# A change to a kernel

A Trainium2 kernel in Tile. Each change is traced through the code before it is run; then its result is given, and at the end why.

## The inputs

From the reference program:

~~~python
kernel_name = 'mk_adj_preln_d4_adj_64_1405c8'
~~~

The reference program's inputs, by name, type and shape:

~~~text
x: float32 [8, 2048, 64]
adj: float32 [2048, 2048]
L0_gnn_embedding: float32 [2048, 16]
L0_gnn_weight: float32 [16, 3, 64, 64]
L0_gnn_bias: float32 [16, 64]
L1_gnn_intervention_value: float32 [1, 64]
L1_gnn_W1: float32 [64, 128]
L1_gnn_b1: float32 [64]
L1_gnn_W2: float32 [64, 64]
L1_gnn_b2: float32 [64]
L2_gnn_w_nl: float32 [64, 2]
L2_gnn_b_nl: float32 [64]
L2_gnn_w_out: float32 [64, 64]
L2_gnn_b_out: float32 [64]
L3_gnn_a: float32 [128, 1]
~~~

## The kernel

This version passes the check below. Parts that the changes do not touch are left out, as marked.

~~~python
from contextlib import ExitStack, nullcontext
import concourse.bass as bass
import concourse.tile as tile
from concourse import mybir
from concourse.masks import make_identity
from concourse._compat import with_exitstack
F32 = mybir.dt.float32
F32R = mybir.dt.float32r
BF16 = mybir.dt.bfloat16
I32 = mybir.dt.int32
U8 = mybir.dt.uint8
U16 = mybir.dt.uint16
# ... lines 13 to 20 left out
def kernel_body(tc: tile.TileContext, *args):
    nc = tc.nc
    with tc.tile_pool(name="flagp", bufs=1) as flagp:
# ... lines 24 to 31 left out
        self._nc, self.on = tc.nc, ()
# ... lines 33 to 51 left out
def uniform_path(
# ... lines 53 to 68 left out
    b_out: bass.AP,
    a: bass.AP,
    out: bass.AP,
):
    nc = InOrder(tc)
    P = 128
    B, N, C = x.shape
    NP = B // 2
    NCH = N // P
    NB = N // 512
    D, K = weight.shape[0], weight.shape[1]
    DG = 512 // C
    G2 = 2 * NCH
    dram = ctx.enter_context(tc.tile_pool(name="dram", bufs=1, space=bass.MemoryType.DRAM))
    pro, prx = ExitStack(), ExitStack()
    psums = [pro.enter_context(tc.tile_pool(name="psump", bufs=1, space=bass.MemoryType.PSUM))]
    consts = ctx.enter_context(tc.tile_pool(name="consts", bufs=1))
    adjp = ctx.enter_context(tc.tile_pool(name="adjp", bufs=1))
    small = ctx.enter_context(tc.tile_pool(name="small", bufs=2))
# ... lines 88 to 94 stand in the diff
        return BT[:, m] if m < KEEP else BTs[m - KEEP]
    def btf(m):
        return BT.bitcast(F32)[:, m] if m < KEEP else BTs[m - KEEP].bitcast(F32)
    xs = [dram.tile([P, NCH, 2 * C], F32, name=f"xs{p}") for p in range(NP)]
    hs = [dram.tile([P, NCH, 2 * C], F32, name=f"hs{p}") for p in range(NP)]
    crowD = dram.tile([1, N], F32, name="crowD")
# ... lines 101 to 108 stand in the diff
    ] for layer in range(2)]
    def bank(tag, name):
        return psums[-1].tile([P, 512], F32, tag=tag, name=name)
    def keep_warm(tag, times):
        warm = bank(tag, "warm")
        for _ in range(times):
            nc.tensor.matmul(warm[:, :P], ones, ones, start=True, stop=True)
    def block(tag, name, bufs):
        return work.tile([P, 4, 2 * C], F32, tag=tag, name=name, bufs=bufs)
    ident = consts.tile([P, P], F32, name="ident")
    nc.gpsimd.memset(ident, 0.0)
    order = [nc.gpsimd.affine_select(
        out=ident, in_=ident, compare_op=ALU.not_equal, fill=1.0, base=0,
        pattern=[[-1, P]], channel_multiplier=1,
# ... lines 123 to 128 stand in the diff
        return slice(4 * nb, 4 * nb + 4)
    def rows_of(a, m):
        return a.rearrange("(b p t) n -> b t p n", p=P, t=4)[m // 4, m % 4]
# ... lines 132 to 137 left out
    def load_x(layer, p, nb, queue=nc.sync):
        acc = block("acc", f"acc_{layer}_{p}_{nb}", 2)
        fill_x(acc, layer, p, nb, queue)
        return acc
    def fill_x(acc, layer, p, nb, queue=nc.sync):
        if layer == 0:
            return queue.dma_start(runs(acc), runs_of(x, p, nb))
        return queue.dma_start(acc, xs[p][:, part(nb), :])
    def load_h(p, nb, name, pool):
        t = pool.tile([P, 4, 2 * C], F32, tag="hb", name=f"hb_{name}", bufs=hbufs[-1])
        nc.sync.dma_start(t, hs[p][:, part(nb), :])
        return t
# ... lines 150 to 162 left out
    def load_planes(layer, p, nb, pool):
        t = pool.tile([P, 512], F32, tag="hb", name=f"pt_{layer}_{p}_{nb}", bufs=hbufs[-1])
        pt = bits(t).rearrange("f (s n) -> f s n", s=2)
# ... lines 166 to 178 left out
    def load_crow(nb, name, tag="crow"):
        t = work.tile([P, 512], F32, tag=tag, name=f"crow_{name}", bufs=2)
        nc.sync.dma_start(t, crowD[:, nb * 512:(nb + 1) * 512].to_broadcast([P, 512]))
        return t
# ... lines 183 to 188 left out
    pending, later = [], []
    powers, firsts, variances, scales = [], [], [], []
    squares, lows, stored, products = [], [], [], []
    ahead = []
    def norm_stages(xt, name, done, out_):
        z = block("z", f"z_{name}", 3)
        g = groups(z)
        mean = small.tile([P, 8], F32, name="mean")
        nc.vector.tensor_reduce(each(mean), nodes(xt), axis=AX.X, op=ALU.add)
        for e in range(2):
            firsts.append(nc.vector.scalar_tensor_tensor(
                split(z)[:, :, e], each(mean)[:, :, e, None].to_broadcast([P, 4, C]), -1.0 / C,
                nodes(xt)[:, :, e], op0=ALU.mult, op1=ALU.add
            ))
        sq = block("sq", f"sq_{name}", 1)
        squares.append(nc.scalar.activation(sq, z, AF.Square))
        yield
        var = small.tile([P, 8], F32, name="var", bufs=3)
        nc.vector.tensor_reduce(var, groups(sq), axis=AX.X, op=ALU.add)
        variances.append(
            nc.vector.tensor_scalar(var, var, 1.0 / C, EPS, op0=ALU.mult, op1=ALU.add)
        )
        rstd = small.tile([P, 8], F32, name="rstd", bufs=3)
        powers.append(nc.gpsimd.tensor_tensor(rstd, var, mhalf, op=ALU.pow))
        yield
        h = z if out_ is None else out_
        scales.append(nc.vector.scalar_tensor_tensor(
            groups(h), g, 0.0, rstd[:, :, None].to_broadcast([P, 8, C]), op0=ALU.max, op1=ALU.mult
        ))
        done(h)
        yield
    def norm_relu(xt, name, done, out_=None):
        n = norm_stages(xt, name, done, out_)
        next(n)
        pending.append([n, 2])
    def go_on():
        with tc.issue_after(ahead.pop().ins) if ahead else nullcontext():
            for e in list(pending):
                next(e[0])
                e[1] -= 1
                if e[1] == 0:
                    pending.remove(e)
        if lastp:
            split_next()
        ahead.clear()
        if later:
            later.pop(0)()
    def all_done():
        while pending:
            go_on()
    copies, joined = [], []
    lastp = []
    hbufs = [2]
    def halves(src, name, pool=None, later=None):
        pool, bufs = (mids[-1], 6) if pool is None else (pool, 4)
        Hq = pool.tile([P, 4, 2 * C], F32R, tag="H", name=f"H_{name}", bufs=bufs)
        Lq = pool.tile([P, 4, 2 * C], F32R, tag="L", name=f"L_{name}", bufs=bufs)
        Hv, Lv = (split(a) if len(src.shape) == 4 else a for a in (Hq, Lq))
        copies.append(nc.scalar.copy(Hv, src))
        def rest():
            lows.append(nc.vector.tensor_tensor(Lv, src, Hv.bitcast(F32), op=ALU.subtract))
        rest() if later is None else later.append(rest)
        return Hq, Lq
    def scaled(ps, out, crow):
        crow, to = (a.rearrange("p (t q) -> p t q", t=4) for a in (crow, out))
# ... lines 254 to 258 left out
    def product(hl, nb, name, out, crow, fill={}, tag="mm"):
        ps = bank(tag, f"bv_{name}")
        chunks(ps, hl, nb, range(NCH), fill)
        return scaled(ps, out, crow)
    def chunks(ps, hl, nb, ms, fill={}):
        for m in ms:
            for i in range(2):
                nc.tensor.matmul(
                    ps, hl[m // 4][i][:, m % 4, :], bt(m)[:, nb * 512:(nb + 1) * 512],
                    start=(m == 0 and i == 0), stop=(m == NCH - 1 and i == 1),
                )
            if m in fill:
                fill[m]()
    def transposed(src, name):
        pt = psums[-1].tile([P, 4, P], F32, tag="tr", name=f"pt_{name}")
        for t in range(4):
            nc.tensor.transpose(pt[:, t, :], src(t), ident)
        return pt
    def to_feat(h, out, name):
        pt = transposed(lambda t: h[:, t, :], name)
        nc.scalar.copy(out, pt.rearrange("p t n -> p (t n)"))
# ... lines 280 to 282 left out
    def term(k, name):
        if k == 1:
            return l0t.tile([P, 512], F32, tag="t1", name=name, bufs=4)
        return l0f.tile([P, 512], F32, tag="tf", name=name, bufs=3)
    def t_rows(k, p, nb):
# ... lines 288 to 303 stand in the diff
    prox = prx.enter_context(tc.tile_pool(name="prox", bufs=1))
    emb = consts.tile([P, NCH, D], F32, name="emb")
    norm_order = tuple((p, nb) for nb in range(NB) for p in range(2))
    x01, x0s, loads = [], [], []
    def load_x01(queue):
        p, nb = norm_order[len(x01)]
        nm = f"x_{p}_{nb}"
        if p == 1:
            t = term(1, nm).rearrange("p (j f) -> p j f", j=4)
        else:
            t = block("acc" if nb < 2 else "crow", nm, 2)
# ... lines 315 to 318 left out
    cols = consts.tile([P, NCH, 1], F32, name="cols")
# ... lines 320 to 342 left out
    def sign(m):
        def half(hf):
            part_ = slice(hf * (N // 2), (hf + 1) * (N // 2))
            signs.append(nc.scalar.activation(bt(m)[:, part_], btf(m)[:, part_], AF.Sign))
        for hf in range(2):
            behind_a(lambda: half(hf), signs)
    crows = []
    def make_crow(nb):
        pg = transposed(lambda t: cols[:, 4 * nb + t, :].to_broadcast([P, P]), f"c_{nb}")
        tag = "crow" if nb < 2 else "acc"
        crow = work.tile([P, 512], F32, tag=tag, name=f"crow_{nb}", bufs=2)
# ... lines 354 to 399 left out
    def back(src, p, nb):
        pt = transposed(lambda t: src[:, t * P:(t + 1) * P], f"t1_{p}_{nb}")
        return halves(pt, f"t1_{p}_{nb}")
# ... lines 403 to 412 left out
    def stage(k, i):
        p, nb = norm_order[k]
# ... lines 415 to 422 left out
        if i == 1:
            behind_v(lambda: next(norms[k]))
        else:
            behind_a(lambda: behind_v(lambda: next(norms[k])), (squares, None, copies)[i])
# ... lines 427 to 434 left out
    def step(p, m, banks):
        for i in range(2):
            for nb, ps in enumerate(banks):
                last = nc.tensor.matmul(
                    ps, hls[p][m // 4][i][:, m % 4, :], bt(m)[:, nb * 512:(nb + 1) * 512],
                    start=(m == 0 and i == 0), stop=(m == NCH - 1 and i == 1),
# ... lines 441 to 447 stand in the diff
    pool_loads(order[0], (
        (row, 0), (row, 1), (xb, 2), (row, 2), (row, 3), (xb, 3), (row, 4),
# ... lines 450 to 455 left out
    behind_a(lambda: signs.append(nc.scalar.activation(
        bt(0)[:, :N // 2], btf(0)[:, :N // 2], AF.Sign
    )), signs)
    stage(0, 2)
    behind_v(lambda: signs.append(nc.vector.tensor_scalar(
        bt(0)[:, N // 2:], btf(0)[:, N // 2:], 0.0, None, op0=ALU.is_gt
# ... lines 462 to 508 left out
    t1T, hl1 = [], []
    for nb in range(NB):
# ... lines 511 to 518 left out
    for nb in range(3):
        to_TD(banks[1][nb], nb)
    nm = "0_1_3a"
    tx = work.tile([P, 512], F32, tag="z", name=f"t1T_{nm}", bufs=3)
    ps = bank("b1", f"bv_{nm}")
    for m in range(NCH):
        if m in (2, 7, 12):
            go_back(1 + m // 5)
        for i in range(2):
            nc.tensor.matmul(
                ps, hls[1][m // 4][i][:, m % 4, :], bt(m)[:, 3 * 512:],
                start=(m == 0 and i == 0), stop=(m == NCH - 1 and i == 1),
            )
    scaled(ps, tx, crows[3])
    store_t(1, 1, 3, tx)
    ahead.clear()
# ... lines 535 to 537 left out
    psums.append(tip.enter_context(tc.tile_pool(
        name="psumt", bufs=2, space=bass.MemoryType.PSUM, reuse_waits="tile"
    )))
# ... lines 541 to 547 stand in the diff
            t.rearrange("p (b c) -> p b c", b=2),
            bass.AP(tensor=src.tensor, offset=src.offset, ap=[[0, P], [0, 2], [1, C]]),
        )
    def col(src, width, name, t=None):
        t = consts.tile([P, width], F32, name=name) if t is None else t
        for hf in range(2):
            nc.sync.dma_start(t[hf * C:(hf + 1) * C, :], src)
        return t
    b2r = consts.tile([P, C], F32, name="b2r")
    nc.sync.dma_start(b2r, b2[None, :].to_broadcast([P, C]))
    b1c = consts.tile([P, 1], F32, name="b1c")
    b1s = consts.tile([P, 1], F32, name="b1s")
    def make_weights():
        col(b1[:, None], 1, "b1c", b1c)
        b2c = col(b2[:, None], 1, "b2c")
# ... lines 563 to 576 stand in the diff
        ps = psums[-1].tile([P, 4, P], F32, tag="tr", name="wP")
        b2b, bnb = b2c.to_broadcast([P, P]), bnl.to_broadcast([P, P])
# ... lines 579 to 594 stand in the diff
    w1e = consts.tile([P, P], F32, name="w1e")
    ivt = consts.tile([P, 1], F32, name="ivt")
    def feat(i, name):
        if i == 0:
            return term(1, name)
        return lastp[0].tile([P, 512], F32, tag="fm", name=name, bufs=4)
    two = (slice(0, C), slice(C, P))
    mapped = []
    def back_two(fTs, wmat, name):
        ps = psums[-1].tile([P, 2, 512], F32, tag="big", name=f"bn_{name}")
        for i, fT in enumerate(fTs):
            for t in range(4):
                for hf in range(2):
                    for bb in range(2):
                        at = t * P + hf * C
                        mapped.append(nc.tensor.matmul(
                            ps[two[hf], bb, (4 * i + t) * C:(4 * i + t + 1) * C],
                            fT[two[bb], at:at + C], wmat[two[bb], two[bb]],
# ... lines 613 to 616 left out
        ps = bank("mm", f"bn_{name}").rearrange("p (t f) -> p t f", t=4)
# ... lines 618 to 623 left out
    def begin_next(n, q):
# ... lines 625 to 627 left out
        nm = f"{layer}_{p}_{q}"
        hl, gT = ops.setdefault(n, ([], []))
# ... lines 630 to 632 left out
        pt = turned.pop(q) if q in turned else load_planes(1, p, q, lastp[0])
# ... lines 634 to 637 left out
    def first_operand(q):
        hl, gT = ops[0]
        hl.append(halves(back_whole(gT[q], w1e, f"u_{q}"), f"u_{q}"))
    def halve_two(n, q):
        if n < NP:
            hl, gT = ops[n]
            ps = back_two(gT[q:q + 2], w1e, f"u_{n}_{q}")
            for i in range(2):
                hl.append(halves(ps[:, 4 * i:4 * i + 4], f"u_{n}_{q + i}"))
    def rows4(r, times=4):
        return r.rearrange("p (b c) -> p b c", b=2)[:, None].to_broadcast([P, times, 2, C])
    def store_h(z, p, nb):
        nc.gpsimd.dma_start(hs[p][:, part(nb), :], z)
    def keep(p, nb, acc, name, more, store=store_h):
        norm_relu(acc, name, lambda z: store(z, p, nb))
        nc.gpsimd.tensor_tensor(nodes(acc), nodes(acc), more, op=ALU.add)
        kept.append(nc.gpsimd.dma_start(xs[p][:, part(nb), :], acc))
    t0s = []
    def restage(p, q):
        h = block("z", f"h_{p}_{q}", 3)
        nc.sync.dma_start(h, hs[p][:, part(q), :])
        t0s.append((h, p, q))
    def turn_t0():
        if t0s:
# ... lines 662 to 671 stand in the diff
    def make_emb(nb):
        if nb == 0:
            for hf in range(2):
                nc.vector.tensor_reduce(
# ... lines 676 to 737 stand in the diff
        bn = work.tile([P, 4, C], F32, tag="bn", name=f"bn_{p}_{nb}", bufs=1)
        nc.sync.dma_start(bn, biasD[:, part(nb), :])
        yt = block("z", f"yt_{p}_{nb}", 3)
# ... lines 741 to 746 left out
        x1s.append((p, nb, acc, yt, bn))
    def x1_add(to=None):
        p, nb, acc, yt, bn = x1s.pop(0)
        nc.vector.tensor_tensor(acc, acc, yt, op=ALU.add)
        nc.vector.tensor_tensor(
            nodes(acc), nodes(acc), bn[:, :, None, :].to_broadcast([P, 4, 2, C]), op=ALU.add
        )
# ... lines 754 to 830 stand in the diff
    psg = pgs.enter_context(tc.tile_pool(
        name="psumg", bufs=2, space=bass.MemoryType.PSUM, reuse_waits="tile"
    ))
    psl = pls.enter_context(tc.tile_pool(
        name="psuml", bufs=1, space=bass.MemoryType.PSUM, reuse_waits="tile"
# ... lines 836 to 842 stand in the diff
            for nb, ps in enumerate(lasts):
                multiply(
                    ps, hl[m // 4][i][:, m % 4, :], bt(m)[:, (nb + 1) * 512:(nb + 2) * 512],
                    start=(m == order_l[0] and i == 0), stop=(m == order_l[-1] and i == 1),
                )
    for m in order_l[:NCH - KEEP]:
        last_step(m)
    l0s.close()
    l0r.close()
# ... lines 852 to 868 stand in the diff
        for hf in range(2):
            nc.sync.dma_start(t2s[g % 2][two[hf]], TD[:, 2, :, cs].rearrange("b i n -> i b n"))
    gens, moved, pys = [], {}, []
    def gen_tile(g, i, h):
        pool = psg if not pys or len(gens) % 3 < 2 else psums[-1]
        tag = "gen" if pool is psg else "genx"
        gens.append(pool.tile([P, 2, 512], F32, tag=tag, name=f"gen_{g}_{i}_{h}"))
        return gens[-1]
# ... lines 877 to 905 stand in the diff
        store_t(2, 3, nb, t)
    ahead.clear()
    pls.close()
    hlp.close()
    mids.pop()
    hbufs.append(1)
# ... lines 912 to 915 left out
    typ = typs.enter_context(tc.tile_pool(name="typ", bufs=1, reuse_waits="tile"))
    pys.append(ExitStack())
    psums.append(pys[0].enter_context(tc.tile_pool(
        name="psumy", bufs=1, space=bass.MemoryType.PSUM, reuse_waits="tile"
    )))
# ... lines 921 to 940 stand in the diff
            yps[g, T] = psums[-1].tile([P, 2, 512], F32, tag="yb", name=f"yb_{g}_{T}")
        u = 2 * T
        if i == 3 * T:
            apply_k(g, u, 1)
            apply_k(g, u + 1, 1)
        else:
# ... lines 947 to 953 stand in the diff
                    ys[:, hf, 2 * T:2 * T + 2, :].rearrange("p s f -> p (s f)"), yp[:, hf]
                )
            if T == 1:
                nb, t = divmod(g, 4)
                yr = ys.rearrange("(x j) h u f -> j x h u f", j=4)
                yd = yD[nb][:, :, :, t].rearrange("t b (j h u) c -> j (t b) h u c", h=2, j=4)
                for j in range(4):
                    nc.gpsimd.dma_start(yd[j], yr[j][:, :, :, j * C:(j + 1) * C])
    def beside(g, at):
        if at == 0:
            split_next()
            go_on()
        elif x1s:
            x1_add()
        else:
            go_on()
        q = g // 4 - 1
        if g % 4 == 2 and q >= 0:
            if at == 0:
                turned[q] = load_planes(1, 0, q, typ)
            else:
                begin_next(0, q)
    def load_again(tag, count):
        t = wp.tile([P, count, N], F32R, tag=tag, name=f"BT_{tag}")
        for i in range(count):
            m = KEEP + len(BTs)
            BTs.append(t[:, i])
            nc.gpsimd.dma_start(bt(m), rows_of(MD, m))
    for g in range(NCH):
# ... lines 983 to 993 left out
            x1_load(0, g // 4)
        if g % 2 and g // 2 < KEEP:
# ... lines 996 to 1003 stand in the diff
    wps.close()
    l0.close()
    pys.pop().close()
    psums.pop()
    pgs.close()
    psums.append(ctx.enter_context(tc.tile_pool(
        name="psum", bufs=2, space=bass.MemoryType.PSUM, reuse_waits="tile"
    )))
    mids.append(ctx.enter_context(tc.tile_pool(name="hlq", bufs=1, reuse_waits="tile")))
    w1vT, w1eT, w2T, wos, w1v2, w1e2, r1e, rbo = (wl[:, i, :] for i in range(8))
# ... lines 1014 to 1019 stand in the diff
    while splits:
# ... lines 1021 to 1025 left out
    def test_load():
        if len(tested) == NCH * NB:
            return
        i, q = divmod(len(tested), NB)
        rows, part_ = slice(i * P, (i + 1) * P), slice(q * 512, (q + 1) * 512)
        st = lastp[0].tile([P, 512], F32, name="st", bufs=3)
        nc.sync.dma_start(st, adj[rows, part_])
        mt = lastp[0].tile([P, 512], BF16, name="mt", bufs=3)
        nc.sync.dma_start(mt, MD[part_, rows], transpose=True)
        tested.append((st, mt))
    def test(k):
        i, q = divmod(k, NB)
        st, mt = tested[k]
# ... lines 1039 to 1055 left out
    def step1(n, p, st, hl, gT):
        last = st == 2
        nm = f"1_{p}_{st}"
# ... lines 1059 to 1073 left out
        def finish_two(nb, ps):
            if not last:
                nc.vector.tensor_tensor(ps, ps, rows4(r1e, 8), op=ALU.add)
            for i in range(2):
                pn = ps[:, 4 * i:4 * i + 4]
# ... lines 1079 to 1108 left out
        fill = {}
        if st == 0:
            fill = {4: lambda: begin_next(n, 3)}
# ... lines 1112 to 1134 left out
        fill = {}
        if last and n + 1 < NP:
            fill = {5: lambda: begin_next(n + 1, 0), 11: lambda: begin_next(n + 1, 1)}
# ... lines 1138 to 1145 left out
        fill = {}
        if last and n + 1 < NP:
            fill = {6: lambda: begin_next(n + 1, 2), 9: lambda: halve_two(n + 1, 0)}
        elif last:
            fill = {
# ... lines 1151 to 1165 left out
    def first_step(hl, gT, crow_of, g_new, hl_new, nm, map_two, maps_two, finish_two, scale, add):
        two_ = [psums[-1].tile([P, 2, 512], F32, tag="big", name=f"bv2_{i}") for i in range(2)]
        sums = [two_[nb // 2][:, nb % 2] for nb in range(NB)]
        def crow(nb):
# ... lines 1170 to 1179 left out
        for nb in range(NB):
# ... lines 1181 to 1192 left out
        nc.on = ()
# ... lines 1194 to 1201 left out
    def layer1(n, p):
        hl, gT = ops[n]
        for st in range(3):
            hl, gT = step1(n, p, st, hl, gT)
# ... lines 1206 to 1212 left out
    def finish2(g, count=1):
        pn = back_two(es[g:g + count], wos, f"2_{g}")
# ... lines 1215 to 1229 left out
        p, nb = divmod(g, NB)
# ... lines 1231 to 1262 left out
        for nb in range(NB):
# ... lines 1264 to 1274 left out
        hl, _ = ops[n]
# ... lines 1276 to 1286 left out
        for nb in range(NB):
# ... lines 1288 to 1305 left out
            e = lastp[0].tile([P, 512], F32, tag="st", name=f"e_{nm}", bufs=3)
# ... lines 1307 to 1314 left out
    for _ in range(3):
# ... lines 1316 to 1341 left out
):
    nc = tc.nc
    P = 128
    B, N, C = x.shape
    NP = B // 2
    NCH = N // P
    NB = N // 512
    D, K = weight.shape[0], weight.shape[1]
    DG = 512 // C
    G2 = 2 * NCH
    consts = ctx.enter_context(tc.tile_pool(name="g_consts", bufs=1))
    adjp = ctx.enter_context(tc.tile_pool(name="g_adjp", bufs=1))
    work = ctx.enter_context(tc.tile_pool(name="g_work", bufs=2))
    small = ctx.enter_context(tc.tile_pool(name="g_small", bufs=2))
    dram = ctx.enter_context(tc.tile_pool(name="g_dram", bufs=1, space=bass.MemoryType.DRAM))
# ... lines 1357 to 1360 left out
        return work.tile([P, NCH, 2 * C], F32, tag="nm", name=name)
    def feat_tile(name):
        return work.tile([P, N], F32, tag="fm", name=name)
    def blk(tag, name, parts=P):
        return work.tile([parts, 512], F32, tag=tag, name=name)
    def bank(tag, name):
        return psum.tile([P, 512], F32, tag=tag, name=name)
# ... lines 1368 to 1373 left out
    def load_x(layer, p):
        xt = work.tile([P, NCH, 2 * C], F32, tag="x", name=f"x_{layer}_{p}")
        if layer == 0:
            for bb in range(2):
                nc.sync.dma_start(
                    xt[:, :, bb * C:(bb + 1) * C], x[2 * p + bb].rearrange("(j p) c -> p j c", p=P)
                )
        else:
            nc.sync.dma_start(xt, xs[p])
        return xt
# ... lines 1384 to 1395 left out
    def norm_relu(xt, name, pad=0):
        if pad:
            h = work.tile([P, NCH, 2, C + pad], F32, tag="nm", name=f"h_{name}")
            hg = h.rearrange("p j b c -> p (j b) c")[:, :, :C]
        else:
            h = node_tile(f"h_{name}")
            hg = groups(h)
        mean = small.tile([P, G2], F32, name="mean")
        nc.vector.tensor_reduce(mean, groups(xt), axis=AX.X, op=ALU.add)
        nc.vector.tensor_scalar(mean, mean, 1.0 / C, None, op0=ALU.mult)
        nc.vector.tensor_tensor(hg, groups(xt), spread(mean, C), op=ALU.subtract)
        var = small.tile([P, G2], F32, name="var")
        for q in range(4):
            sq = blk("blkb", f"sq_{name}_{q}")
            nc.scalar.activation(sq.rearrange("p (g c) -> p g c", c=C), hg[:, 8 * q:8 * q + 8, :], AF.Square)
            nc.vector.tensor_reduce(
                var[:, 8 * q:8 * q + 8], sq.rearrange("p (g c) -> p g c", c=C), axis=AX.X, op=ALU.add
            )
        nc.vector.tensor_scalar(var, var, 1.0 / C, EPS, op0=ALU.mult, op1=ALU.add)
        rstd = small.tile([P, G2], F32, name="rstd")
        nc.gpsimd.tensor_tensor(rstd, var, mhalf, op=ALU.pow)
        nc.vector.scalar_tensor_tensor(
            hg, hg, 0.0, spread(rstd, C), op0=ALU.max, op1=ALU.mult
        )
        return h
    def adj_mm(v, nb, name):
        ps = bank("mm", f"av_{name}_{nb}")
# ... lines 1423 to 1427 left out
        for nb in range(NB):
# ... lines 1429 to 1458 left out
        for hf in range(2):
# ... lines 1460 to 1480 left out
    def two_halves(src, width, name, pool=None):
        t = (pool or consts).tile([P, width], F32, name=name)
        for hf in range(2):
            nc.sync.dma_start(t[hf * C:(hf + 1) * C, :], src)
        return t
    def row(src, reps, name, pool=None):
# ... lines 1487 to 1489 left out
    def block_diag_T(src, name, pool=None):
        st = blk("blka", f"st_{name}", C)
        for hf in range(2):
            nc.sync.dma_start(st[:, hf * C:(hf + 1) * C], src)
        ps = bank("tr", f"ps_{name}")
# ... lines 1495 to 1497 left out
        for hf in range(2):
# ... lines 1499 to 1509 left out
        for hf in range(2):
# ... lines 1511 to 1517 left out
        ps = bank("tr", "ps_r1e")
# ... lines 1519 to 1524 left out
        ps = bank("tr", "ps_b1s")
# ... lines 1526 to 1529 left out
        ivt = consts.tile([1, 2 * C], F32, name="ivt")
        for hf in range(2):
# ... lines 1532 to 1545 left out
        nm = f"0_{p}"
        t1T = feat_tile(f"t1T_{p}")
        t1 = node_tile(f"t1_{p}")
        for nb in range(NB):
# ... lines 1550 to 1568 left out
        for nb in range(NB):
# ... lines 1570 to 1595 left out
        ps = psum.tile([P, 4, 2 * C], F32, tag="big", name=f"bn_{name}")
# ... lines 1597 to 1605 left out
        steps = 3
# ... lines 1607 to 1609 left out
        for nb in range(NB):
# ... lines 1611 to 1645 left out
        for nb in range(NB):
# ... lines 1647 to 1655 left out
        for nb in range(NB):
# ... lines 1657 to 1680 left out
        S = l3p.tile([P, 2], F32, name="S", bufs=1)
# ... lines 1682 to 1687 left out
        E = l3p.tile([P, NCH, 2], F32, name="E")
# ... lines 1689 to 1692 left out
        nc.scalar.activation(E, s2, AF.Exp, bias=qe_col)
# ... lines 1694 to 1699 left out
        nc.vector.tensor_tensor(hg, hg, spread(Ef, C), op=ALU.mult)
# ... lines 1701 to 1769 left out
    nxt = {}
    nxt["x"] = x_next
    nxt["h"] = norm_relu(x_next, "0_0")
    for n in range(4 * NP):
# ... lines 1774 to 1777 left out
        if layer == 3 and p == 0:
            l3p = l3.enter_context(tc.tile_pool(name="g_l3p", bufs=2))
            ones = l3p.tile([P, P], F32, name="ones", bufs=1)
# ... lines 1781 to 1784 left out
        xt, h, sc = nxt["x"], nxt["h"], nxt.get("sc")
# ... lines 1786 to 1816 left out
    arrays, args = {}, []
# ... lines 1818 to 1821 left out
    for i, (shape, dtype) in enumerate(_OUTS):
# ... lines 1823 to 1829 left out
~~~

## The check

Each version is built for the chip and then run in the instruction-level simulator with its race detector on. The run must end, and the outputs must be finite and agree with the reference within bounds. A version can fail by a data race, a semaphore race, a deadlock, NaN or inf, wrong values, a read of memory that it has not written, or a refusal by the build. The simulator fills memory that was never written with NaN and refuses most reads of bytes that still belong to an earlier tile. Tile gives a tile its slot at its first write; tiles of one tag take their slots in the order in which the code first writes them, while other ready work may be reordered; a deadlock over slots is found when the kernel is built.

## Change 1, to the kernel above

~~~diff
--- before.py
+++ after.py
@@ -88,7 +88,7 @@
     work = ctx.enter_context(tc.tile_pool(name="work", bufs=2))
     rights, mids = [ExitStack()], []
     adjh = rights[0].enter_context(tc.tile_pool(name="adjh", bufs=1, side="right"))
-    KEEP = 4
+    KEEP = 3
     BT = adjp.tile([P, KEEP, N], F32R, name="BT")
     BTs = [adjh.tile([P, N], F32R, name=f"BT_{m}") for m in range(KEEP, NCH)]
     def bt(m):
@@ -101,8 +101,8 @@
     biasD = dram.tile([P, NCH, C], F32, name="biasD")
     TD = dram.tile([B, K, C, N], F32, name="TD")
     yD = [dram.tile([4, B, 32, 4, C], F32, name=f"yD{nb}") for nb in range(NB)]
-    embD = dram.tile([P, NCH, P + C], F32, name="embD")
-    wgD = dram.tile([P, D, 2 * P], F32, name="wgD")
+    embD = dram.tile([P, NCH, P], F32, name="embD")
+    wgD = dram.tile([2 * D, 4, K * D * C], F32, name="wgD")
     MD = dram.tile([N, N], BF16, name="MD")
     hp = [[
         dram.tile([NB, 2, P, 512], U16, name=f"hp{layer}_{p}") for p in range(NP)
@@ -123,6 +123,8 @@
     )]
     ones = consts.tile([P, P], F32, name="ones")
     nc.vector.memset(ones, 1.0)
+    onesr = bt(NCH - 1)[:, :P]
+    nc.vector.tensor_copy(onesr, ones)
     mhalf = consts.tile([P, 8], F32, name="mhalf")
     nc.gpsimd.memset(mhalf, -0.5)
     def part(nb):
@@ -288,16 +290,12 @@
         return TD[2 * p:2 * p + 2, k, :, nb * 512:(nb + 1) * 512]
     def store_t(k, p, nb, t):
         (nc.gpsimd if k else nc.scalar).dma_start(t_rows(k, p, nb), t)
-    def norm_0(p, nb, also=None, xt=None):
+    def norm_0(p, nb, also, xt):
         def done(z):
-            if also is not None:
-                also(z)
-            stored.append(
-                (nc.gpsimd if xt is None else nc.scalar).dma_start(hs[p][:, part(nb), :], z)
-            )
-        if xt is not None:
-            return norm_stages(xt, f"0_{p}_{nb}", done, None)
-        norm_relu(x0s.pop(0), f"0_{p}_{nb}", done)
+            also(z)
+            if p < 2:
+                stored.append(nc.scalar.dma_start(hs[p][:, part(nb), :], z))
+        return norm_stages(xt, f"0_{p}_{nb}", done, None)
     hlp = ExitStack()
     mids.append(hlp.enter_context(tc.tile_pool(name="hlp", bufs=1)))
     chain, kept = [], []
@@ -441,7 +439,20 @@
                 )
         return last
     banks = [[bank(f"b{4 * p + nb}", f"bv_{p}_{nb}a") for nb in range(4 - p)] for p in range(2)]
-    keep_warm("tr", 34)
+    keep_warm("tr", 14)
+    side = [bank(f"b{i}", f"side_{i}") for i in range(4)]
+    def beside_ones(rows, width, times):
+        for i in range(times):
+            r = i % (P // rows)
+            nc.tensor.matmul(
+                side[r][:, :width], onesr[rows * r:rows * r + rows],
+                onesr[rows * r:rows * r + rows, :width], start=True, stop=True,
+            )
+    beside_ones(64, P, 32)
+    beside_ones(P, P, 8)
+    beside_ones(64, C, 16)
+    beside_ones(32, P, 16)
+    keep_warm("tr", 8)
     for _ in range(2):
         load_x01(nc.sync)
     row, dia, xb = load_adj, load_dg, lambda k: load_x01(nc.gpsimd)
@@ -541,7 +552,6 @@
     l0s, l0r = ExitStack(), ExitStack()
     l0f = l0s.enter_context(tc.tile_pool(name="l0f", bufs=1))
     l0q = l0r.enter_context(tc.tile_pool(name="l0q", bufs=1, side="right"))
-    wgs = l0q.tile([P, D, 2 * P], F32, name="wgs")
     wD = dram.tile([P, 8, P], F32, name="wD")
     def fill_row(t, src):
         nc.sync.dma_start(
@@ -563,14 +573,16 @@
         bnl = col(b_nl[:, None], 1, "bnl")
         wn = col(w_nl, 2, "wnl")
         ws = consts.tile([P, 1], F32, name="wsum")
-        raw = block("z", "wz0", 3)
+        raw, tr = (block("acc", f"wz{i}", 2) for i in range(2))
         nc.gpsimd.memset(raw, 0.0)
+        row = work.tile([P, P], F32, tag="bn", name="row_o", bufs=1)
+        fill_row(row, b_out)
+        col(iv.rearrange("o c -> c o"), 1, "ivt", ivt)
         for i, w in enumerate((w1[:, :C], w1[:, C:], w2, w_out)):
             for hf in range(2):
                 hs_ = slice(hf * C, (hf + 1) * C)
                 nc.sync.dma_start(raw[hs_, i, hs_], w)
         yield
-        tr, pr = (block("z", f"wz{i}", 3) for i in (1, 2))
         nc.vector.tensor_copy(tr, transposed(lambda t: raw[:, t, :], "wT"))
         nc.vector.tensor_copy(w1e, tr[:, 1])
         yield
@@ -579,16 +591,15 @@
         pairs = ((raw[:, 2], tr[:, 0]), (raw[:, 2], tr[:, 1]), (b2b, tr[:, 1]), (bnb, tr[:, 3]))
         for i, (lhsT, rhs) in enumerate(pairs):
             nc.tensor.matmul(ps[:, i, :], lhsT, rhs, start=True, stop=True)
+        pr = term(0, "wz2").rearrange("p (i n) -> p i n", i=4)
         nc.vector.tensor_copy(pr, ps)
         p1 = bank("tr", "wb1s")
         nc.tensor.matmul(p1[:, :1], tr[:, 0], b2c, start=True, stop=True)
         nc.vector.tensor_tensor(b1s, p1[:, :1], b1c, op=ALU.add)
-        fill_row(raw[:, 0, :], b_out)
-        nc.vector.tensor_tensor(pr[:, 3, :], pr[:, 3, :], raw[:, 0, :], op=ALU.add)
+        nc.vector.tensor_tensor(pr[:, 3, :], pr[:, 3, :], row, op=ALU.add)
         nc.vector.tensor_scalar(wn, wn, INV_SQRT2, None, op0=ALU.mult)
         nc.vector.tensor_tensor(ws, wn[:, 0:1], wn[:, 1:2], op=ALU.add)
         nc.vector.tensor_scalar(tr[:, 3, :], tr[:, 3, :], ws, None, op0=ALU.mult)
-        col(iv.rearrange("o c -> c o"), 1, "ivt", ivt)
         nc.gpsimd.dma_start(wD[:, 0:4], tr)
         nc.gpsimd.dma_start(wD[:, 4:8], pr)
         yield
@@ -662,10 +673,10 @@
             h, p, nb = t0s.pop(0)
             t0T = to_feat(h, term(0, f"t0T_{p}_{nb}"), f"t0_{p}_{nb}")
             store_t(0, p, nb, t0T)
-    rows_ = [consts.tile([P, 1], F32, name=f"rows_{hf}") for hf in range(2)]
+    rows_ = [consts.tile([P, 1], F32, name=f"rows_{hf}") for hf in range(3)]
     e4s = []
     def repeat_emb(nb):
-        e4 = block("z", f"e4_{nb}", 3).rearrange("p t (r d) -> p t r d", r=8)
+        e4 = block("sq", f"e4_{nb}", 1).rearrange("p t (r d) -> p t r d", r=8)
         for r in range(8):
             nc.gpsimd.tensor_copy(e4[:, :, r], emb[:, part(nb), :])
         e4s.append(e4)
@@ -676,62 +687,65 @@
                     rows_[hf], ident.rearrange("p (r h d) -> p h r d", h=2, d=D)[:, hf],
                     axis=AX.XY, op=ALU.add,
                 )
+            nc.vector.tensor_tensor(rows_[2], rows_[0], rows_[1], op=ALU.subtract)
         e4 = e4s.pop(0)
-        et = term(0, f"et_{nb}").rearrange("p (t n) -> p t n", t=4)
         pt = transposed(lambda t: e4[:, t].rearrange("p r d -> p (r d)"), f"e_{nb}")
-        nc.scalar.copy(et, pt)
-        nc.scalar.dma_start(embD[:, part(nb), :P], et)
-        e2 = term(0, f"e2_{nb}")[:, :4 * C].rearrange("p (t j n) -> p (t j) n", t=4, j=4)
-        ev = et.rearrange("p t (j h n) -> p h (t j) n", j=4, h=2)
-        nc.vector.tensor_scalar(e2, ev[:, 0], rows_[0], None, op0=ALU.mult)
-        nc.vector.scalar_tensor_tensor(e2, ev[:, 1], rows_[1], e2, op0=ALU.mult, op1=ALU.add)
-        nc.gpsimd.dma_start(embD[:, part(nb), P:], e2.rearrange("p (t j) n -> p t (j n)", t=4))
+        eh = l0f.tile([P, 512], F32R, tag="tf", name=f"eh_{nb}", bufs=3)
+        el = term(0, f"el_{nb}")
+        parts(el, eh, pt.rearrange("p t n -> p (t n)"))
+        nc.gpsimd.dma_start(embD[:, part(nb), :], el.rearrange("p (t n) -> p t n", t=4))
+    def parts(out, high, src):
+        nc.scalar.copy(high, src)
+        nc.vector.tensor_scalar(out, src, rows_[1], None, op0=ALU.mult)
+        nc.vector.scalar_tensor_tensor(
+            out, high.bitcast(F32), rows_[2], out, op0=ALU.mult, op1=ALU.add
+        )
     def make_wg():
-        wr = []
+        wr = {}
         for k, tag in ((2, "acc"), (0, "acc"), (1, "sq")):
-            wr.append(work.tile([P, 512], F32, tag=tag, name=f"wr_{k}", bufs=1 + (tag == "acc")))
+            wr[k] = work.tile([P, 512], F32, tag=tag, name=f"wr_{k}", bufs=1 + (tag == "acc"))
             nc.sync.dma_start(
-                wr[-1], weight[:, k].rearrange("d (g i) o -> d g (i o)", g=8)
+                wr[k], weight[:, k].rearrange("d (g i) o -> d g (i o)", g=8)
             )
         pick = work.tile([P, 8, 2, D], F32, tag="bn", name="pick", bufs=1)
         for up in range(2):
             nc.vector.tensor_copy(pick[:, :, up], ident.rearrange("p (d g) -> p g d", g=8))
         yield
-        for k, t in zip((2, 0, 1), wr):
+        nc.vector.tensor_tensor(wr[0], wr[0], wr[2], op=ALU.subtract)
+        nc.vector.tensor_scalar(wr[2], wr[2], 2.0, None, op0=ALU.mult)
+        for k in (2, 0, 1):
             ps = psums[-1].tile([P, 2, 512], F32, tag="wt", name=f"wt_{k}")
-            rows = t.rearrange("p (i o) -> p i o", i=8)
+            if k == 2:
+                rows = wr[k].rearrange("p (i u r o) -> p r i u o", u=2, r=4, o=8)
+            else:
+                rows = wr[k].rearrange("p (i r o) -> p r i o", r=4, o=D)
             for g in range(8):
                 for r in range(4):
                     nc.tensor.matmul(
                         ps[32 * r:32 * r + 32, g // 4, (g % 4) * P:(g % 4 + 1) * P],
-                        pick[:, g].rearrange("p u d -> p (u d)"), rows[:, :, D * r:D * r + D],
+                        pick[:, g].rearrange("p u d -> p (u d)"), rows[:, r],
                         start=(g % 4 == 0), stop=(g % 4 == 3),
                     )
-            pv = ps.rearrange("p a f -> p (a f)").rearrange("p (q o) -> p o q", o=D)
-            to = [wgs[:, :, q * C:(q + 1) * C] for q in range(4)]
+            pv = ps.rearrange("p a f -> p (a f)")
+            if k != 1:
+                st = l0q.tile([P, D, 1 + (k < 2), C], F32, tag=f"wst{k}", name=f"wst_{k}")
+            hq = l0q.tile([P, D, C], F32R, tag="whq", name=f"whq_{k}")
             if k == 2:
-                for q, hf in ((2, 0), (3, 1)):
-                    nc.vector.tensor_scalar(
-                        to[q], pv, rows_[hf], 2.0, op0=ALU.mult, op1=ALU.mult
+                for u in range(2):
+                    parts(
+                        st.rearrange("p (j u) z i -> p u j (z i)", u=2)[:, u],
+                        hq.rearrange("p (j u) i -> p u j i", u=2)[:, u],
+                        pv.rearrange("p (i u j) -> p u j i", u=2, j=8)[:, u],
                     )
             else:
-                nc.vector.tensor_scalar(to[k], pv, rows_[0], None, op0=ALU.mult)
-            if k == 0:
-                nc.vector.scalar_tensor_tensor(
-                    to[0], to[2], -0.5, to[0], op0=ALU.mult, op1=ALU.add
-                )
+                parts(st[:, :, k], hq, pv.rearrange("p (i o) -> p o i", o=D))
+            if k:
+                f0 = (k - 1) * 2 * D * C
+                for r in range(4):
+                    sv = st[32 * r:32 * r + 32].rearrange("p o k i -> p (o k i)")
+                    nc.sync.dma_start(wgD[:, r, f0:f0 + sv.shape[1]], sv)
             yield
-        nc.gpsimd.dma_start(wgD, wgs)
-        yield
     wg_steps = make_wg()
-    def source(kind, p, q):
-        if kind == "b":
-            t = l0q.tile([P, 512], F32, tag="hb", name=f"t1b_{q}", bufs=hbufs[-1])
-            nc.sync.dma_start(t, t_rows(1, p, q))
-            return lambda: back(t, p, q)
-        h = load_h(p, q, f"0_{p}_{q}", l0q)
-        t0s.append((h, p, q))
-        return lambda: halves(h, f"0_{p}_{q}")
     x1s = []
     def x1_load(p, nb):
         acc = load_x(0, p, nb)
@@ -754,77 +768,86 @@
         keep(p, nb, acc, f"1_{p}_{nb}", b2r[:, None, None].to_broadcast([P, 4, 2, C]),
              lambda z, p, nb: to(z) if to else splits.append(lambda: store_planes(z, 1, p, nb)))
     steps = make_weights()
-    rounds = [("b", 0), ("b", 1), ("a", 2), ("b", 2), ("a", 3), ("b", 3)]
-    hl, rows_c, t1T_0 = hl1, [], t1T
+    rounds = [("b", 0), ("a", 2), ("b", 1), ("b", 2), ("a", 3), ("b", 3)]
+    crows_t = crows[:2] + [l0q.tile([P, 512], F32, name=f"cr_{nb}") for nb in (2, 3)]
+    for nb in (2, 3):
+        nc.gpsimd.tensor_copy(crows_t[nb], crows[nb])
+    hl_of = {("b", 0): hl1, **{key: [] for key in rounds[1:]}}
+    zs_t, t1b, t1_of, acts = {}, {}, {}, {}
+    def at(i, m, f, *args):
+        acts.setdefault((i, m), []).append(lambda: f(*args))
     def load_ahead(i):
-        rows_c.append(load_crow(i % 4, f"0_{i}"))
-        if i < 8:
-            x0s.append(load_x(0, 2 + i // 4, i % 4))
-        if i // 4 in (2, 4):
-            restage(i // 8 - 1, i % 4)
+        b, q = divmod(i, 4)
+        if b in (0, 3):
+            x0s.append(load_x(0, 2 if b == 0 else 3, q))
+        elif b == 1:
+            t1b[q] = work.tile([P, 512], F32, tag="z", name=f"t1b_{q}", bufs=3)
+            nc.sync.dma_start(t1b[q], t_rows(1, 1, q))
+        if b in (2, 4):
+            restage(b // 2 - 1, q)
+    def half(p, q):
+        z = zs_t[p, q]
+        hl_of["a", p].append(halves(z, f"0_{p}_{q}"))
+        t0s.append((z, p, q))
+    def turn(p, q):
+        hl_of["b", p].append(back(t1b[q] if p == 1 else t1_of[p, q], p, q))
+    def store_chunk(m):
+        nc.gpsimd.dma_start(rows_of(MD, m), btf(m))
+    for p, b in ((2, 0), (3, 12)):
+        for q, (i, m) in enumerate(((b + 1, 5), (b + 2, 5), (b + 3, 9), (b + 4, 2))):
+            at(i, m, half, p, q)
+    for p, places in (
+        (1, ((5, 8), (6, 8), (7, 5), (7, 10))), (2, ((9, 8), (10, 8), (11, 5), (11, 10))),
+        (3, ((17, 8), (18, 8), (19, 8), (20, 4))),
+    ):
+        for q, place in enumerate(places):
+            at(*place, turn, p, q)
+    for i in (1, 2, 3, 4, 8, 9, 10, 11, 13, 14, 15, 16, 17, 18, 19, 20):
+        at(i, 12, turn_t0)
+    at(16, 14, turn_t0)
+    for q in range(NB):
+        at(3 + q, NCH, repeat_emb, q)
+        at(4 + q, 6 if q == 0 else 3, make_emb, q)
+        at(q, NCH, store_t, 1, 0, q, t1T[q])
+    at(4, -1, next, steps)
+    at(6, 6, next, steps)
+    at(6, 13, next, steps)
+    at(8, -1, next, wg_steps)
+    for i, m in ((9, 4), (10, 4), (11, 2)):
+        at(i, m, next, wg_steps)
+    for k, m in enumerate(range(KEEP, NCH)):
+        at(5 + k, NCH, store_chunk, m)
+    def act(i, m):
+        for f in acts.pop((i, m), ()):
+            f()
     load_ahead(0)
     nc.on = ("tensor", "vector", "scalar", "gpsimd", "sync")
     for n, (kind, p) in enumerate(rounds):
-        after = rounds[n + 1] if n + 1 < len(rounds) else None
         own = kind == "a"
-        nxt, srcs, t1T = [], {}, []
-        for nb in range(NB if after else 1):
+        for nb in range(NB if n + 1 < len(rounds) else 1):
             i = 4 * n + nb
             nm = f"0_{p}_{nb}{kind}"
-            crow = rows_c.pop(0)
-            waiting = len(t0s)
-            load_ahead(i + 1)
-            if after and not own:
-                srcs[nb] = source(*after, nb)
-            if i < 8:
-                norm_0(2 + i // 4, nb)
-            if i < 4:
-                repeat_emb(i)
-            elif i == 8:
-                next(wg_steps)
-            elif i == 12:
-                next(steps)
-            fill = {}
-            if 0 < i < 5:
-                fill[4] = lambda i=i: make_emb(i - 1)
-            elif i == 14:
-                fill[3] = fill[14] = lambda: next(steps)
-            elif 9 <= i < 12:
-                fill[4] = lambda: next(wg_steps)
-            def make(q, src):
-                return lambda: nxt.append(src[q]())
-            def turn(q, tiles, p):
-                return lambda: nxt.append(back(tiles[q], p, q))
-            if own and nb > 0:
-                fill[8] = turn(nb - 1, t1T, p)
-            elif after and not own:
-                if nb in (1, 2):
-                    fill[8] = make(nb - 1, srcs)
-                elif nb == 3:
-                    fill[6] = make(2, srcs)
-                    fill[10] = make(3, srcs)
-            if kind == "b" and nb == 0 and n and rounds[n - 1][0] == "a":
-                fill[4] = late
-            if waiting:
-                fill[12] = turn_t0
-            t = product(hl, nb, nm, term(1 if own else 2, f"t{2 - own}T_{nm}"), crow, fill=fill)
+            fill = {m: (lambda m=m: act(i, m)) for j, m in list(acts) if j == i and 0 <= m < NCH}
+            if n in (0, 3):
+                pn = 2 if n == 0 else 3
+                norm = norm_0(pn, nb, lambda z, key=(pn, nb): zs_t.update({key: z}), x0s.pop(0))
+                next(norm)
+                for m in (3, 7):
+                    fill[m] = lambda f=fill.get(m, lambda: None): (next(norm), f())
+            if i < 20:
+                load_ahead(i + 1)
+            act(i, -1)
+            t = product(
+                hl_of[kind, p], nb, nm, term(1 if own else 2, f"t{2 - own}T_{nm}"), crows_t[nb],
+                fill=fill,
+            )
             store_t(1 if own else 2, p, nb, t)
             if own:
-                t1T.append(t)
-            if i == 12:
-                next(wg_steps)
-            go_on()
-            go_on()
-            if i < NB:
-                store_t(1, 0, i, t1T_0[i])
-            elif 8 <= i < 8 + NCH - KEEP:
-                nc.gpsimd.dma_start(rows_of(MD, i - 8 + KEEP), btf(i - 8 + KEEP))
-        if own:
-            def late(nxt=nxt, t1T=t1T, p=p):
-                nxt.append(back(t1T[3], p, 3))
-        if after:
-            hl = nxt
-    all_done()
+                t1_of[p, nb] = t
+            act(i, NCH)
+    assert not acts and not t0s and not pending
+    hl = hl_of["b", 3]
+    ahead.clear()
     tip.close()
     psums.pop()
     pgs, pls = ExitStack(), ExitStack()
@@ -836,7 +859,7 @@
     ))
     multiply = nc.tensor.matmul
     lasts = [psl.tile([P, 512], F32, tag=f"l{nb}", name=f"bv_3_{nb}c") for nb in range(1, NB)]
-    crow_l = rows_c + [load_crow(2, "l_2"), load_crow(3, "l_3", "acc")]
+    crow_l = [crows_t[1], load_crow(2, "l_2"), load_crow(3, "l_3", "acc")]
     order_l = tuple(range(KEEP, NCH)) + tuple(range(KEEP))
     def last_step(m):
         for i in range(2):
@@ -852,17 +875,22 @@
     rights.pop().close()
     wps = ExitStack()
     wp = ctx.enter_context(tc.tile_pool(name="wp", bufs=1, side="right", reuse_waits="tile"))
-    wg = wp.tile([P, D, 2 * P], F32, tag="A", name="wg")
+    wg = wp.tile([P, 2, K * D * C], F32R, tag="A", name="wg")
     w1s = [wp.tile([P, P, C], F32, tag="BC"[i], name=f"w1_{i}") for i in range(2)]
-    w2 = wp.tile([P, C, C], F32, tag="D", name="w2")
-    nc.sync.dma_start(wg, wgD)
+    w2 = wp.tile([P, P, C // 2], F32, tag="D", name="w2")
     typ0 = wps.enter_context(tc.tile_pool(name="typ0", bufs=1, side="right", reuse_waits="tile"))
     tts = [typ0.tile([P, B, P], F32, name="tt_0")]
     t2s = [typ0.tile([P, B, P], F32, name="t2_0")]
     es_ = {}
     def load_e(g):
-        es_[g] = typ0.tile([P, P + C], F32, tag="E", name=f"E_{g}", bufs=2)
-        nc.sync.dma_start(es_[g], embD[:, g])
+        es_[g] = typ0.tile([P, P], F32R, tag="E", name=f"E_{g}", bufs=3)
+        nc.gpsimd.dma_start(es_[g], embD[:, g])
+    def load_wg():
+        for i in range(8):
+            rho, c = divmod(i, 4)
+            nc.gpsimd.dma_start(
+                wg[D * i:D * i + D], wgD[D * (c // 2):D * (c // 2) + D, 2 * rho:2 * rho + 2]
+            )
     def load_group(g):
         cs = slice(g * P, (g + 1) * P)
         nc.sync.dma_start(tts[g % 2], TD[:, :2, :, cs].rearrange("b k i n -> (k i) b n"))
@@ -877,29 +905,30 @@
     def make_w(g, i):
         e = es_[g]
         ps = [gen_tile(g, i, h) for h in range(2)]
-        if i < 4:
-            w, per, at = w1s[g % 2], 4, 4 * i
-            wide, row, cols_ = P, e[:, :P], slice(0, P)
-        else:
-            w, per, at = w2, 8, 8 * (i - 4)
-            wide, row, cols_ = C, e[:, P:], slice(P, 2 * P)
-        for o in range(per):
-            for r in range(4):
-                rs = slice(32 * r, 32 * r + 32)
+        k2 = i > 3
+        n0 = 8 * (i - 4 if k2 else i)
+        for o in range(8):
+            q, n = divmod(n0 + o, D // 2 if k2 else D)
+            at = 2 * D * C * k2 + n * P
+            for r in range(2):
+                rs = two[r]
                 multiply(
-                    ps[r // 2][:, r % 2, o * wide:(o + 1) * wide],
-                    wg[rs, at + o, cols_], row[rs, :], start=True, stop=True,
+                    ps[r].rearrange("p a f -> p (a f)")[:, o * P:(o + 1) * P],
+                    wg[rs, q, at:at + P], e[rs, :], start=True, stop=True,
                 )
+        w, per = (w2, D) if k2 else (w1s[g % 2], 2 * D)
         for h in range(2):
-            to = w.rearrange("p n (r o) -> p r n o", r=4)[:, 2 * h:2 * h + 2, :, at:at + per]
-            src = ps[h].rearrange("p r (o n) -> p r n o", o=per)
-            moved[h] = (nc.vector.tensor_copy, nc.scalar.copy)[h](to, src)
+            src = ps[h].rearrange("p a f -> p (a f)").rearrange("p (o n) -> p n o", o=8)
+            moved[h] = (nc.vector.tensor_copy, nc.scalar.copy)[h](
+                w[:, :, per * h + n0:per * h + n0 + 8], src
+            )
     load_e(0)
     load_e(1)
+    load_wg()
     load_group(0)
     for k, m in enumerate(order_l[NCH - KEEP:]):
         last_step(m)
-        for i in ((0, 1), (2, 3), (4,), (5,))[k]:
+        for i in ((0, 1), (2, 3), (4, 5))[k]:
             make_w(0, i)
     for nb in range(1, NB):
         t = scaled(lasts[nb - 1], term(1, f"t2T_0_3_{nb}c"), crow_l[nb - 1])
@@ -921,20 +950,29 @@
     tts.append(typ.tile([P, B, P], F32, name="tt_1"))
     t2s.append(typ.tile([P, B, P], F32, name="t2_1"))
     yps, yss = {}, {}
-    def apply_k(g, u, k, hfs=(0, 1)):
+    def apply_k(g, u, k):
         T, s_ = divmod(u, 2)
         yp, tt, t2 = yps[g, T], tts[g % 2], t2s[g % 2]
         wa = w1s[g % 2].rearrange("p (j q) o -> p q j o", j=4)
-        wb = w2.rearrange("p (j n) o -> p n j o", j=4)
-        for hf, t in ((hf, t) for hf in hfs for t in range(4)):
-            n_ = 8 * T + 4 * s_ + t
-            q_ = D * hf + n_
-            lhsT, rhs = ((tt, wa[:, q_]), (t2[two[hf]], wb[two[hf], n_]))[k]
+        wb = w2.rearrange("p (j q) o -> p q j o", j=4)
+        def one(hf, t, lhsT, rhs, cs, start, stop):
+            q_ = D * hf + 8 * T + 4 * s_ + t
+            out = yp[32 * t:32 * t + 32, hf, s_ * 4 * C:(s_ + 1) * 4 * C]
             multiply(
-                yp[32 * t:32 * t + 32, hf, s_ * 4 * C:(s_ + 1) * 4 * C],
-                lhsT.rearrange("p b (j q) -> p (b j) q", j=4)[:, :, q_], rhs,
-                start=(k == 1 and s_ == 0), stop=(k == 0 and s_ == 1),
+                out.rearrange("p (j o) -> p j o", j=4)[:, :, cs],
+                lhsT.rearrange("p b (j q) -> p (b j) q", j=4)[:, :, q_], rhs[:, q_],
+                start=start, stop=stop,
             )
+        if k == 0:
+            for hf in range(2):
+                for t in range(4):
+                    one(hf, t, tt, wa, slice(0, C), False, s_ == 1)
+            return
+        for first in range(2):
+            for t in range(4):
+                for par in range(2):
+                    cs = slice(32 * par, 32 * par + 32)
+                    one(par ^ first, t, t2[two[par]], wb[two[par]], cs, not first and s_ == 0, False)
     def apply_w(g, i):
         T = i // 3
         if i in (0, 3):
@@ -947,7 +985,7 @@
             apply_k(g, u + i % 3 - 1, 0)
         if i in (2, 5):
             if T == 0:
-                yss[g] = typ.tile([P, 2, 4, 4 * C], F32, tag="ys", name=f"ys_{g}", bufs=2)
+                yss[g] = typ0.tile([P, 2, 4, 4 * C], F32, tag="ys", name=f"ys_{g}", bufs=2)
             ys, yp = yss[g], yps[g, T]
             for hf in range(2):
                 (nc.scalar.copy, nc.vector.tensor_copy)[hf](
@@ -996,8 +1034,7 @@
             nc.gpsimd.dma_start(rows_of(MD, g // 2), btf(g // 2))
         if g == NCH - 2:
             BTs.clear()
-            load_again("A", 2)
-            load_again("B", 4)
+            load_again("A", 3)
     nc.on = ("tensor", "gpsimd")
     typs.close()
     hbufs.append(2)
@@ -1014,6 +1051,7 @@
     lastp.append(ctx.enter_context(tc.tile_pool(name="lastp", bufs=1)))
     last_z = []
     x1_add(last_z.append)
+    load_again("B", 4)
     load_again("C", 4)
     load_again("D", 2)
     all_done()
~~~

### Trace

1. The diff, hunk by hunk.
- `KEEP` 4→3: `BT`, `BTs`, `order_l`, `load_again`.
- `embD` becomes [P,16,128]; `wgD` becomes [2D,4,K·D·C].
- New `onesr = bt(NCH - 1)[:, :P]`, written by VectorE.
- `norm_0` stores `hs` only for `p < 2`.
- Warm-up: `side` tiles on PSUM tags b0–b3, `beside_ones`.
- `wgs` removed.
- `make_weights`: `raw`, `tr` on "acc", `row` on "bn", `pr` on "tf".
- Third `rows_`; `e4` on "sq"; `parts`; `eh`, `el` on "tf".
- `make_wg`: `st`, `hq` in `l0q`, stores to `wgD`.
- Rounds rescheduled by `at`/`act`; `crows_t`.
- `crow_l`; `wg` F32R, `w2` [P,P,32], `load_wg`, "E" bufs 3.
- `make_w`, `apply_k` re-tiled; `ys` to `typ0`; `load_again` counts.

2. Sizes. `two = (slice(0, C), slice(C, P))` gives C=64. Sixteen groups and four `nb` give NCH=16, N=2048. `weight[:, k].rearrange("d (g i) o -> d g (i o)", g=8)` into 128 partitions gives D=16. K=3, NP=4.

3. Do the chunk counts close? The `make_w` tuple has 3 entries for `order_l[13:]`. Reloads are 3+4+4+2 = 13 = NCH−KEEP. Tag A holds `wg` at 2·3072·4 = 24576 B and `load_again("A", 3)` at 3·8192 = 24576 B. Tag D is 128·32·4 = 16384 B, as before. `store_chunk` covers m=3..15 at i=5..17; chunks 0..2 go out by `g // 2 < KEEP`. Every chunk of `MD` has a writer.

4. Is `onesr` safe? The copy writes F32R into chunk 15's tile before the adjacency load overwrites it; Tile tracks the warm-up matmuls as readers of that tile, so the load waits. The code of `load_adj` is left out.

5. Do the warm-up row tiles collide? The Trainium skill, "PSUM — Partial Sum Buffer", states that TensorE writes from different row tiles into one bank collide unless synchronised. `beside_ones(64, P, 32)`: r=0 rows 0–63 → `side[0]`, r=1 rows 64–127 → `side[1]`. `beside_ones(32, P, 16)`: rows 0, 32, 64, 96 → `side[0..3]`. Inside each call a row tile owns its bank. Across calls `side[1]` passes from rows 64–127 (i=15) to rows 32–63 two matmuls later, in another tiling mode; the measured case is row tiles of one mode, so this stays a possibility only. The tags: `side` is written before `banks[0]` on bufs=1 tags and has no reader, so the slots free. Pool `psump` keeps b0–b6 plus tr, 8 banks.

6. `make_w`, run by hand. i=0: n0=0, o=0..7, q=0, at=n·128 up to 1023. i=3: n0=24, q=1, n=8..15, at+P=2048. i=5: n0=8, q=1, at=2048+n·128, ending at 3072, the row length. Row tile r writes `ps[r]`, its own two-bank tile; each output of 128 columns lies within one bank, and no accumulation is open. Writes reach `w1s` columns 32h+n0..+8 (0..63) and `w2` columns 16h+{0,8}..+8 (0..31). Both are covered.

7. Is `wg` fully written? `load_wg` i=0..7 fills partitions 16i..16i+15 from `wgD` rows 0–15 or 16–31, r pair 2·rho. `wgD[:, r, 2048:3072]` is stored at k=2 with f0=2048 and width 16·1·64; `wgD[:, r, 0:2048]` at k=1 with f0=0, using the `st` of k=0 holding both slices. The F32→F32R cast is issued from `nc.gpsimd`, the queue that casts. Partitions alternate high, high, low, low on the weight side against high/low on `e`, giving four cross terms; `wr[0]−wr[2]` and `2·wr[2]` reproduce the old factors.

8. `apply_k` with k=1, s_=0. The order is `first`, `t`, `par`. With first=0: (t=0, par=0) reads `t2[0:64]` and writes `yp[0:32, 0]`; (t=0, par=1) reads `t2[64:128]` and writes `yp[0:32, 1]`; and so on to (t=3, par=1), rows 64–127 into `yp[96:128, 1]`. So bank 0 belongs to the lower row tile, bank 1 to the upper. The next matmul is first=1, t=0, par=0: `one(par ^ first, ...)` gives hf=1, rows 0–63 into `yp[0:32, 1]`. Then par=1 puts rows 64–127 into `yp[0:32, 0]`. Both banks change row tile with nothing between. The call for u+1 follows at once: its (first=0, t=0, par=1) sends rows 64–127 to bank 1 three matmuls after rows 0–63 wrote `yp[96:128, 1]`.

9. Does a line order those writes? The Trainium skill, "TensorE: Matmul & The Clock Gate", states that matmuls start and end in program order but that those on different row groups run concurrently, starting about 4 ns apart. In bank 1, quadrant 0, the upper-tile write is matmul 2 of the call and the lower-tile write is matmul 9, seven issues later; the outputs are 128 columns wide. All go to one tile `yp` on one engine, and Tile gives two TensorE instructions queue order only. The removed code bound `t2[two[hf]]` to bank `hf`, so each row tile had its bank. The new code drops that binding and no semaphore, manual edge or separate tile is printed. `multiply = nc.tensor.matmul` goes through `InOrder`, whose body is left out. This is a row-tile conflict on one bank and quadrant, present on every group from g=0, T=0.

10. Do the written-bits hold there? At s_=0, first=0, each (hf, t) gets exactly one `start`, which clears its bank and quadrant. The first=1 writes take the other 32-column halves with bits clear and overwrite; s_=1 overwrites fresh columns; k=0 then adds. The sums are right if no write is lost.

11. Do the generators and lists balance? `steps` has three yields and three `next` calls at (4,−1), (6,6), (6,13). `wg_steps` has four yields and calls at (8,−1), (9,4), (10,4), (11,2). `t0s` receives 4+4 from `half` and 4+4 from `restage`, 16 in all, against 17 `turn_t0` calls, one of which may be idle. `half(2,0)` at (1,5) reads `zs_t[2,0]`, set at (0,7); `half(2,3)` at (4,2) precedes chunk m=12 that needs it; `turn(3,3)` at (20,4) likewise.

12. Do "z" slots (3) cycle? Write order: z_2_0..z_2_3 at i=0..3, `t1b[0]` issued at i=3, `t1b[1..3]` at i=4..6. z_2_0 frees at (1,12), before z_2_3. `t1b[0]` needs z_2_1, freed at (2,12). `t1b[1]` needs z_2_2, freed (3,12); `t1b[2]` needs z_2_3, freed (4,12); `t1b[3]` needs `t1b[0]`, freed (5,8). In round 3, z_3_3 at i=15 needs z_3_0, freed (13,12), and the restage issued at i=15 needs z_3_1, freed (14,12). Each slot is released ahead of its next writer.

13. Space. `l0q` loses `wgs` (16 KiB) and "hb" (4 KiB) and gains 4+8+4+4 KiB. `adjp` shrinks 8 KiB while `adjh` grows 8 KiB. `wp` grows 8 KiB against that saving. `ys` adds 16 KiB to `typ0` and leaves `typ`. Several pools are left out, so the total cannot be formed.

14. Weighing. Counts, coverage, values and the "z" slots close. The fault certain to be present is the swap of row tiles over the two banks of `yp` in `apply_k`, steps 8 and 9. A lack of SBUF space or a slot cycle at build would come earlier but is not shown by printed lines, and the mode change of step 5 is only possible. The forecast is a PSUM bank conflict between unordered TensorE writes.

Verdict before the run: it fails with a data race (chance of passing: 36 in 100).

### Result

The version failed with a data race.

~~~text
PsumBankConflict: PSUM bank conflict (core 0): PE WRITE(yb_0_0_2635) and the earlier PE WRITE(yb_0_0_2635) both use PSUM bank 5, partitions 0-31, and nothing orders them: the earlier instruction is PE instruction #1501 and engine PE is only synchronized with PE instructions through #1483. PSUM collision: two Tensor Engine matmuls from different row tiles (stationary operands at SBUF partitions 64 and 0, tiling mode 64x32) write the same PSUM bank quadrant (partitions 0-31 and 0-31) without ordering. The PE array runs different row tiles of one tiling mode concurrently; on trn2 this is NRT error 1004 (PSUM_COLLISION) at 4 or more fp32 columns per matmul and silently wrong sums at 1-2 columns.
Prior Instruction I-2637 :  PE Matmult wait:S[DMAHW1_49]>=176 out=[dt.float32@yb_0_0_2635_set+544:[[1024, 32], [64, 4], [1, 32]]] in=[dt.float32@w2_2427_set+262656:[[4096, 64], [1024, 4], [1, 32]], dt.float32@t2_0_2432_set+65552:[[1024, 64], [32, 32]]] start_tensor_calc=True stop_tensor_calc=False tile_size=(64, 32) tile_position=(64, 0) 
Current Instruction I-2644 :  PE Matmult out=[dt.float32@yb_0_0_2635_set+512:[[1024, 32], [64, 4], [1, 32]]] in=[dt.float32@w2_2427_set+512:[[4096, 64], [1024, 4], [1, 32]], dt.float32@t2_0_2432_set+16:[[1024, 64], [32, 32]]] start_tensor_calc=False stop_tensor_calc=False tile_size=(64, 32) tile_position=(0, 0) 
~~~

## Trying a fix

Steps 8 and 9 found it: I-2637 is the second matmul of `apply_k` with k=1, rows 64-127, and I-2644 the ninth, rows 0-63, both in PSUM bank 5, partitions 0-31. Each row tile needs its own bank, so the bank must follow `par`, not `hf`.

~~~diff
--- before.py
+++ after.py
@@ -956,22 +956,20 @@
         wa = w1s[g % 2].rearrange("p (j q) o -> p q j o", j=4)
         wb = w2.rearrange("p (j q) o -> p q j o", j=4)
-        def one(hf, t, lhsT, rhs, cs, start, stop):
-            q_ = D * hf + 8 * T + 4 * s_ + t
-            out = yp[32 * t:32 * t + 32, hf, s_ * 4 * C:(s_ + 1) * 4 * C]
-            multiply(
-                out.rearrange("p (j o) -> p j o", j=4)[:, :, cs],
-                lhsT.rearrange("p b (j q) -> p (b j) q", j=4)[:, :, q_], rhs[:, q_],
-                start=start, stop=stop,
-            )
-        if k == 0:
-            for hf in range(2):
-                for t in range(4):
-                    one(hf, t, tt, wa, slice(0, C), False, s_ == 1)
-            return
-        for first in range(2):
+        for hf in range(2):
             for t in range(4):
+                q_ = D * hf + 8 * T + 4 * s_ + t
                 for par in range(2):
-                    cs = slice(32 * par, 32 * par + 32)
-                    one(par ^ first, t, t2[two[par]], wb[two[par]], cs, not first and s_ == 0, False)
+                    c0 = (2 * hf + s_) * 2 * C
+                    out = yp[32 * t:32 * t + 32, par, c0:c0 + 2 * C]
+                    if k:
+                        lhsT, rhs = t2[two[par]], wb[two[par]][:, q_]
+                    else:
+                        lhsT, rhs = tt, wa[:, q_][:, :, 32 * par:32 * par + 32]
+                    multiply(
+                        out.rearrange("p (j o) -> p j o", j=4),
+                        lhsT.rearrange("p b (j q) -> p (b j) q", j=4)[:, :, q_], rhs,
+                        start=(k == 1 and s_ == 0 and hf == 0),
+                        stop=(k == 0 and s_ == 1 and hf == 1),
+                    )
     def apply_w(g, i):
         T = i // 3
@@ -988,7 +986,9 @@
                 yss[g] = typ0.tile([P, 2, 4, 4 * C], F32, tag="ys", name=f"ys_{g}", bufs=2)
             ys, yp = yss[g], yps[g, T]
-            for hf in range(2):
-                (nc.scalar.copy, nc.vector.tensor_copy)[hf](
-                    ys[:, hf, 2 * T:2 * T + 2, :].rearrange("p s f -> p (s f)"), yp[:, hf]
+            yv = ys[:, :, 2 * T:2 * T + 2, :].rearrange("p h s f -> p h (s f)")
+            yv = yv.rearrange("p h (w c o) -> p c h w o", c=2, o=32)
+            for par in range(2):
+                (nc.scalar.copy, nc.vector.tensor_copy)[par](
+                    yv[:, par], yp[:, par].rearrange("p (h w o) -> p h w o", h=2, o=32)
                 )
             if T == 1:
~~~

With k=1, rows 0-63 now write only bank 0 of `yp` and rows 64-127 only bank 1. Each bank holds 2·2·4·32 = 512 columns, with one start per quadrant, issued first. The k=0 product is split into two 32-column parts per node, and the copies restore the layout of `ys`. The new risks are the strided copies and the extra matmuls; a later fault in the rewritten rounds or reloads may have been hidden. Passing is somewhat likelier than not. Chance of passing: 70 in 100.

The patched version passed the check.

The run confirms that binding the bank of `yp` to the row tile removes the conflict and leaves the outputs within bounds; it is not a chip run. The patch cures the fault and adds no wait. "The bank must follow `par`" is too strong: a wait between the two writes would also do. It gives up the single 64-column k=0 product: 16 matmuls per call, where there were 8. Neither hunk was tested alone.

## Why change 1 failed

The rule that decides the case stands in the message and in the Trainium skill, "PSUM — Partial Sum Buffer": different row tiles of one tiling mode must not write one bank × quadrant unordered, even at disjoint columns. Before the change, `t2[two[hf]]` always wrote bank `hf`, so each row tile kept its own bank.

A chip could be harmed if two such writes overlap in time (not run): the message names error 1004 at four or more fp32 columns per matmul, and these outputs have 4 × 32 = 128, but the two reported writes are seven issues apart.

The trace in hindsight. Steps 8 and 9 decided it, by following the bank and the row tile of each matmul in issue order. The results settle that SBUF space and slots held at build (steps 12 and 13), and that `InOrder`, left out in step 9, adds no wait between these matmuls. The pass of the patched version also bears out the counts, coverage and values of steps 3, 6 and 7. The mode change on `side[1]` in step 5 drew no report and stays in the patched version; its effect on a chip is not run. Steps 4, 9 and 13 rested on left-out lines.

To carry over. When a change re-tiles matmuls with fewer than 128 contraction rows, list the stationary start partition, bank and quadrant of each one, and check that no bank × quadrant receives writes from two row tiles of one mode without a wait. An index such as `par ^ first` that separates the bank from the row tile is the place to look.
